# A change to a kernel

A Trainium2 kernel in raw Bass. Each change is traced through the code before it is run; then its result is given, and at the end why.

## The inputs

The reference program's inputs, by name, type and shape:

~~~text
L0_attn_x: float32 [2, 1024, 128]
L0_attn_miu_x: float32 [1, 1, 128]
L0_attn_lambda_: float32 [5, 1, 1, 128]
L0_attn_A_lora: float32 [128, 160]
L0_attn_B_lora: float32 [5, 32, 128]
L0_attn_td_miu: float32 [1, 1, 128]
L0_attn_td_A: float32 [128, 64]
L0_attn_td_B: float32 [64, 128]
L0_attn_u: float32 [2, 64]
L0_attn_Wr: float32 [128, 128]
L0_attn_Wk: float32 [128, 128]
L0_attn_Wv: float32 [128, 128]
L0_attn_Wg: float32 [128, 128]
L0_attn_Wo: float32 [128, 128]
L0_attn_gn_gamma: float32 [128]
L0_attn_gn_beta: float32 [128]
L0_ffn_router_w: float32 [128, 16]
L0_ffn_w1: float32 [16, 128, 256]
L0_ffn_b1: float32 [16, 256]
L0_ffn_w2: float32 [16, 256, 128]
L0_ffn_b2: float32 [16, 128]
L0_c: float32 [2, 128]
L0_wmod: float32 [128, 768]
L1_attn_Wq: float32 [128, 512]
L1_attn_Wk: float32 [128, 512]
L1_attn_Wv: float32 [128, 512]
L1_attn_Wo: float32 [512, 128]
L1_ffn_gate_w: float32 [8, 128]
L1_ffn_w1: float32 [8, 128, 704]
L1_ffn_w2: float32 [8, 704, 128]
L1_ffn_w3: float32 [8, 128, 704]
L1_c: float32 [2, 128]
L1_wmod: float32 [128, 768]
~~~

## The kernel

This version passes the check below. Parts that the changes do not touch are left out, as marked.

~~~python
from contextlib import ExitStack
import numpy as np
import concourse.bass as bass
from concourse import mybir
F32 = mybir.dt.float32
I32 = mybir.dt.int32
U32 = mybir.dt.uint32
ALU = mybir.AluOpType
ACT = mybir.ActivationFunctionType
AX = mybir.AxisListType
P = 128
BATCH, SEQ, C = 2, 1024, 128
CHUNKS = SEQ // P
TILES = BATCH * CHUNKS
LN_EPS = 1e-5
RW_HEADS, RW_DIM = 2, 64
LORA = 32
MIXES = 5
TD_RANK = 64
LEAF = 32
# ... lines 21 to 27 left out
HL_HEADS, HL_DIM = 16, 32
GROUPS = HL_HEADS * HL_DIM // P
HPG = P // HL_DIM
# ... lines 31 to 46 left out
def shape_constants():
# ... lines 48 to 55 left out
    parts["decay_row"] = np.broadcast_to(GAMMA ** (col + 1.0), (P, P))
# ... lines 57 to 79 left out
def bass_adaln_stack(nc, t, out):
    ctx = ExitStack()
    with ctx:
# ... lines 83 to 87 left out
        def cst(name):
            a, b = CONST_AT[name]
            return const[:, a:b]
# ... lines 91 to 97 left out
        bank = [quad[:, i, :] for i in range(4)]
        bank.append(None)
        pair = ctx.enter_context(nc.psum_tensor("pair", [P, 1024], F32))
        bank[4] = ctx.enter_context(nc.psum_tensor("bank6", [P, 512], F32))
        bank.append(ctx.enter_context(nc.psum_tensor("bank7", [P, 512], F32)))
        W1 = {n: sb(f"hla_w{n}", [P, HL_HEADS * HL_DIM]) for n in "qkv"}
        W1["o"] = sb("hla_wo", [P, GROUPS, C])
        s_w1 = sem("s_w1")
        blank = sb("blank", [P, 2, PAY])
        s_fill = sem("s_fill1")
        t["moe1_slots"] = nc.dram_tensor("moe1_slots", (SLOTS1, PAY), F32, kind="Internal").ap()
        t["moe1_out"] = nc.dram_tensor("moe1_out", (2 * BATCH * SEQ + T1, C), F32, kind="Internal").ap()
        t["moe1_w"] = nc.dram_tensor("moe1_w", (E1_LIVE, P, EXPERT1), F32, kind="Internal").ap()
        t["moe0_slots"] = nc.dram_tensor("moe0_slots", (SLOTS, PAY0), F32, kind="Internal").ap()
# ... lines 112 to 128 left out
        with nc.cleanup_on_exit():
            setup_phase(nc, t, const, x_sb, eps_pow, mod_col, mod_row, sbw, bank, cst, W0T, s_w0, mv0, rstd0,
                        blank)
            rwkv_phase(nc, t, const, x_bc, eps_pow, mod_col, mod_row, bank, pair, cst, W0T, s_w0, mv0, rstd0, W1, s_w1,
                       s_w2, sbw[:, 0], h_all, blank, s_fill, router, s_router, gate, s_gate)
        with nc.sbuf_tensor("hT_all", [P, TILES, P], F32) as hT_all:
            with nc.cleanup_on_exit():
                expert_phase(nc, t, const, h_pay, bank + halves, cst, router, s_router, gate, gate_rows, s_gate, yt,
                             weight, s_back)
                layer1_phase(nc, t, const, x_sb, x_bc, eps_pow, sbw[:, 1], mod_col, mod_row, quad, bank, pair, cst,
                             hT_all, W1, s_w1, s_w2, s_fill, gate_rows, yt, weight, s_back, out)
# ... lines 140 to 154 left out
def setup_phase(nc, t, const, x_sb, eps_pow, mod_col, mod_row, sbw, bank, cst, W0T, s_w0, mv, rstd,
                blank):
    with ExitStack() as ctx:
# ... lines 158 to 249 left out
        def _(pe):
            pe.wait_ge(s_silu, 3)
            pe.wait_ge(s_wmod, 16)
            for layer in range(2):
                for n, part in enumerate((0, 1, 3, 4)):
                    at = (layer * 4 + n) * 2
                    last = pe.matmul(bank[0][:, at:at + 2], wmod[:, layer, part * C:(part + 1) * C],
                                     silu_c[:, layer, :], start=True, stop=True)
            last.then_inc(s_cols, 1)
            for layer in range(2):
                for g, part in enumerate((2, 5)):
                    for b in range(BATCH):
                        at = (g * 2 + b) * C
                        pe.matmul(bank[1 + layer][:, at:at + C], silu_c[:, layer, b:b + 1].to_broadcast([P, P]),
                                  wmod[:, layer, part * C:(part + 1) * C], start=True, stop=True)
                for k, part in enumerate((3, 4)):
                    for b in range(BATCH):
                        at = (k * 2 + b) * C
                        last = pe.matmul(bank[3 + layer][:, at:at + C], silu_c[:, layer, b:b + 1].to_broadcast([P, P]),
                                         wmod[:, layer, part * C:(part + 1) * C], start=True, stop=True)
                last.then_inc(s_rows, 1)
def rwkv_phase(nc, t, const, x_bc, eps_pow, mod_col, mod_row, bank, pair, cst, W0T, s_w0, mv, rstd, W1, s_w1, s_w2, sbw,
               h_all, blank, s_fill, router, s_router, gate, s_gate1):
    with ExitStack() as ctx:
# ... lines 274 to 329 left out
        s_r = sem("s_r")
        s_k = sem("s_k")
        s_tot = sem("s_tot")
        s_rc = sem("s_rc")
        s_leafmm = sem("s_leafmm")
        s_prod = sem("s_prod")
        s_leaf = sem("s_leaf")
        s_att = sem("s_att")
        s_off = sem("s_off")
        s_ktT = sem("s_ktT")
        s_ktm = sem("s_ktm")
        s_kv = sem("s_kv")
        s_state = sem("s_state")
        s_gn = sem("s_gn")
        s_grs = sem("s_grs")
        s_yn = sem("s_yn")
        s_zt = sem("s_zt")
        s_z = sem("s_z")
        s_zg = sem("s_zg")
        s_o = sem("s_o")
        s_gate = sem("s_gate")
        s_gated = sem("s_gated")
        s_gT = sem("s_gT")
        s_iter = sem("s_iter")
        h_bc = h_all.rearrange("p (b c) n -> p b c n", b=BATCH)
        nst = sb("nst", [P, BATCH, 6])
        nmv = sb("nmv", [P, BATCH, 2])
        nrstd = sb("nrstd", [P, BATCH])
        s_nst, s_nrstd, s_nmod = sem("s_nst"), sem("s_nrstd"), sem("s_nmod")
        block = ctx.enter_context(nc.Block())
        flat = "p b n -> p (b n)"
        lv = [mm for mm in range(LEVELS)]
        def halves(a, m):
            return a[:, :].rearrange("p (k h e) -> p k h e", h=2, e=1 << m)
        def per(a, m):
            return a[:, :].rearrange("p (k h) -> p k h", h=2)
        def mixed(f):
            at = N if f == 3 else 0
            return bank[(1, 2, 3, 0, 0)[f]][:, at:at + N]
        @block.sync
        def _(sp):
            sp.dma_start(router[:, :], t["L0_ffn_router_w"]).then_inc(s_router, 16)
# ... lines 372 to 378 stand in the diff
            sp.dma_start(staged[:, :, F1:F1 + TAIL1], w1[:, :, MAIN1:F1]).then_inc(s_w2, 16)
            sp.dma_start(staged[:, :, F1 + TAIL1:2 * F1], w1[:, :, 0:MAIN1]).then_inc(s_w2, 16)
            for e in range(E1_LIVE):
                sp.dma_start(t["moe1_w"][e, :, 2 * F1:2 * F1 + MAIN1].rearrange("p (f n) -> p f n", f=FULL1),
                             t["moe_w2"][e, 0:MAIN1, :].rearrange("(f p) n -> p f n", p=P)).then_inc(s_w2, 16)
            sp.dma_start(staged[0:TAIL1, :, 2 * F1 + MAIN1:],
                         t["moe_w2"][:, MAIN1:F1, :].rearrange("e p n -> p e n")).then_inc(s_w2, 16)
            sp.dma_start(staged[TAIL1:P, :, 2 * F1 + MAIN1:],
                         blank[TAIL1:P, 0:1, 0:C].to_broadcast([P - TAIL1, E1_LIVE, C])).then_inc(s_w2, 16)
            slots = t["moe1_slots"].rearrange("(q k p) n -> k p q n", k=2, p=P)
            for k in range(2):
                sp.dma_start(slots[k], blank[:, k:k + 1, :].to_broadcast([P, SLOTS1 // T1, PAY])).then_inc(s_fill, 16)
        LOADS = 16 * len(W0T)
        def start(eng, i):
            if not isinstance(i, int) or i:
                eng.wait_ge(s_state, i * 3)
            eng.wait_ge(s_gT, i + 1)
        def steps(eng, front, step, tail):
            front()
            step(0, 0, True, False)
            for j in range(0, CHUNKS // 2 - 1):
                step(j * 2 + 1, 1, True, True)
                step(j * 2 + 2, 0, True, True)
            step(CHUNKS - 1, 1, False, True)
            for part in tail:
                part(CHUNKS - 1, 1)
        @block.vector
        def _(dve):
            dve.wait_ge(s_w0, LOADS)
            dve.memset(state[:, :, :], 0.0).then_inc(s_zero, 1)
            dve.memset(att[:, :, :], 0.0).then_inc(s_zero, 1)
            dve.memset(hT[:, :, P:P + 1], 0.0).then_inc(s_zero, 1)
            dve.wait_ge(s_zero, 3)
            def norm(n):
                dve.tensor_copy(hT[:, :, 0:1], hT[:, :, P:P + 1]).then_inc(s_xn, 1)
                for b in range(BATCH):
                    dve.tensor_scalar(xn[:, b, :], x_bc[:, b, bass.ds(n, 1), :],
                                      mv[:, bass.ds(n + b * CHUNKS, 1), 0:1], rstd[:, bass.ds(n + b * CHUNKS, 1)],
                                      ALU.subtract, ALU.mult).then_inc(s_xn, 1)
            def lora_input(n):
                dve.wait_ge(s_dxa, n + 1)
                dve.scalar_tensor_tensor(out=xm[:, :, :], in0=dxa[:, :, :], scalar=miu[:, 0:1], in1=hT[:, :, 1:],
# ... lines 421 to 435 left out
            def statistics(n, q):
# ... lines 437 to 439 left out
                dve.nop(nofuse=True)
# ... lines 441 to 453 left out
            def moe_input(n, q):
# ... lines 455 to 458 left out
                dve.nop(nofuse=True)
# ... lines 460 to 527 left out
        def _(pool):
# ... lines 529 to 540 left out
            def deviation(n, q):
                pool.wait_ge(s_gn, n * 8 + 8)
                pool.nop(nofuse=True)
# ... lines 544 to 555 left out
            def moe_deviation(n, q):
                pool.wait_ge(s_nst, n * 4 + 4)
                pool.nop(nofuse=True)
# ... lines 559 to 587 left out
        def _(act):
# ... lines 589 to 603 left out
            def take_k_v(n, q):
                act.wait_ge(s_proj, n * 3 + 1)
                act.activation(kls[q][0][:, :], bank[2][:, 0:N], ACT.Copy).then_inc(s_evac, 1)
                act.activation(vs[q][:, :, :], bank[2][:, N:2 * N].rearrange("p (b n) -> p b n", b=BATCH),
                               ACT.Copy).then_inc(s_evac, 1)
            def take_decay_r_g(n, q):
# ... lines 610 to 614 left out
                act.activation(rls[q][0][:, :], bank[3][:, 0:N], ACT.Copy).then_inc(s_evac, 1)
# ... lines 616 to 627 left out
            def step(i, q, prepare, tail):
                rl, kl = rls[q], kls[q]
                start(act, i)
                for m in lv:
# ... lines 632 to 635 left out
                    act.activation(halves(rl[m + 1], m)[:, :, 0], halves(rl[m], m)[:, :, 0],
                                   ACT.Copy).then_inc(s_rc, 1)
                    act.activation(halves(kl[m + 1], m)[:, :, 1], halves(kl[m], m)[:, :, 1],
                                   ACT.Copy).then_inc(s_rc, 1)
# ... lines 640 to 646 left out
                act.activation(ktm[:, :, :], bank[4][:, 0:N].rearrange("p (b n) -> p b n", b=BATCH),
                               ACT.Copy).then_inc(s_ktm, 1)
# ... lines 649 to 653 left out
                act.activation(att[0:64, :, 64:128], scores[0:64, :, 160:224], ACT.Copy).then_inc(s_off, 1)
                act.activation(att[0:32, :, 32:64], scores[0:32, :, 224:256], ACT.Copy).then_inc(s_off, 1)
                act.activation(att[64:96, :, 96:128], scores[64:96, :, 224:256], ACT.Copy).then_inc(s_off, 1)
# ... lines 657 to 660 left out
        def _(pe):
# ... lines 662 to 667 left out
            def lora(n):
                pe.wait_ge(s_xm, n + 1)
                pe.matmul(bank[1][:, 0:N], a_lora[:, 0:P], xm[:, :, :].rearrange(flat), start=True, stop=True)
                pe.matmul(bank[1][3 * LORA:4 * LORA, N:2 * N], a_lora[:, P:P + LORA], xm[:, :, :].rearrange(flat),
                          start=True, stop=True, tile_position=(0, 3 * LORA)).then_inc(s_lora, 1)
            def mix(n):
# ... lines 674 to 676 left out
                for f in range(4):
                    rows = slice(f * LORA, (f + 1) * LORA)
                    pe.matmul(mixed(f), b_pad[rows, f, :], lh[rows, :], start=True, stop=True,
                              tile_position=(f * LORA, 0))
                rows = slice(3 * LORA, 4 * LORA)
                pe.matmul(mixed(4), b_last[rows, :], lh4[rows, :], start=True, stop=True,
                          tile_position=(3 * LORA, 0)).then_inc(s_mix, 1)
# ... lines 684 to 708 left out
            def leaf_scores(slot, k_op, r_op):
                for u in range(4):
                    h, b = u // 2, u % 2
                    rows = slice(h * RW_DIM, (h + 1) * RW_DIM)
                    for k in range(4):
                        cols = slice(b * P + k * LEAF, b * P + (k + 1) * LEAF)
                        pe.matmul(pair[k * LEAF:(k + 1) * LEAF, u * 256 + slot * LEAF:u * 256 + (slot + 1) * LEAF],
                                  k_op[rows, cols], r_op[rows, cols], start=True, stop=True,
                                  tile_position=(h * RW_DIM, k * LEAF))
# ... lines 718 to 722 left out
            def keep_busy(count, of=4):
                for _ in range(count):
                    pe.matmul(bank[of][:, 0:N], cst("ident"), const[:, 0:N], start=True, stop=True)
# ... lines 726 to 730 left out
            def step(i, q, prepare, tail):
# ... lines 732 to 739 left out
                pe.nop(nofuse=True)
                leaf_scores(0, kd, rd)
                for m in (1, 2, 3, 4):
# ... lines 743 to 745 left out
                    pe.nop(nofuse=True)
# ... lines 747 to 761 left out
                pe.nop(nofuse=True)
                for b in range(BATCH):
                    for k in (0, 2):
                        s0 = b * P + k * LEAF
                        for h in range(RW_HEADS):
                            rows, at = slice(h * RW_DIM, (h + 1) * RW_DIM), (h * BATCH + b) * 256
                            pe.matmul(pair[k * LEAF:(k + 1) * LEAF, at + 224:at + 256],
                                      kl[5][rows, s0:s0 + LEAF], rl[5][rows, s0 + LEAF:s0 + 2 * LEAF], start=True,
                                      stop=True, tile_position=(h * RW_DIM, k * LEAF))
                for b in range(BATCH):
                    for h in range(RW_HEADS):
                        rows, at = slice(h * RW_DIM, (h + 1) * RW_DIM), (h * BATCH + b) * 256
                        last = pe.matmul(pair[0:64, at + 160:at + 224], kl[6][rows, b * P:b * P + 64],
                                         rl[6][rows, b * P + 64:b * P + 128], start=True, stop=True,
                                         tile_position=(h * RW_DIM, 0))
# ... lines 777 to 791 left out
                for b in range(BATCH):
                    pe.matmul(bank[5][:, b * P:(b + 1) * P], rl[7][:, b * P:(b + 1) * P], state[:, b, :],
                              start=True, stop=False, skip_group_check=True)
                    for h in range(RW_HEADS):
                        pe.matmul(bank[5][:, b * P + h * RW_DIM:b * P + (h + 1) * RW_DIM], att[:, h * BATCH + b, :],
                                  v_sb[:, b, h * RW_DIM:(h + 1) * RW_DIM], start=False, stop=True,
                                  skip_group_check=True)
                pe.wait_ge(s_ktm, i + 1)
                for b in range(BATCH):
                    last = pe.matmul(bank[5][:, N + b * P:N + (b + 1) * P], ktm[:, b, :], v_sb[:, b, :], start=True,
                                     stop=True, skip_group_check=True)
# ... lines 803 to 810 left out
def expert_phase(nc, t, const, h_pay, bank, cst, router, s_router, gate, gate_rows, s_gate, yt, weight, s_back):
    with ExitStack() as ctx:
# ... lines 813 to 832 left out
        place = sb("r_place", [P, E0, TILES])
# ... lines 834 to 866 left out
        def _(sp):
            sp.wait_ge(s_zero, 3)
            slots = t["moe0_slots"].rearrange("(q p a) n -> q p (a n)", p=P, a=8)
            for q in range(FILLS):
                sp.dma_start(slots[q], zero[:, :, :].rearrange("p a n -> p (a n)")).then_inc(s_fill, 16)
# ... lines 872 to 932 left out
        def _(act):
            for g in range(NG):
                act.wait_ge(s_xt, g + 1)
                act.activation(hT[g][:, :, :], bank[g][:, :].rearrange("p (k n) -> p k n", k=GROUP),
                               ACT.Copy).then_inc(s_ht, 1)
            act.wait_ge(s_grow, 1)
            act.activation(gate_rows[:, :, :], bank[6][:, 0:E1_LIVE * C].rearrange("p (e n) -> p e n", e=E1_LIVE),
                           ACT.Copy).then_inc(s_growc, 1)
# ... lines 941 to 1085 left out
def layer1_phase(nc, t, const, x_sb, x_bc, eps_pow, sbw, mod_col, mod_row, quad, bank, pair, cst, hT_all, W, s_w1, s_w2,
                 s_fill, gate_rows, yt, weight, s_back, out):
    with ExitStack() as ctx:
# ... lines 1089 to 1092 left out
        PER = BATCH * GROUPS
        UNITS = CHUNKS * PER
        LAST = UNITS - PER
        D = HL_DIM
        H = range(HPG)
        J = range(GROUPS)
        hT = [sb(f"h_hT{b}", [P, P]) for b in range(BATCH)]
        qk = [sb(f"h_qk{k}", [P, 2, P]) for k in range(PER)]
        vt = [sb(f"h_vt{k}", [P, P]) for k in range(PER)]
        kqt = [sb(f"h_kqt{k}", [P, 2, P]) for k in range(PER)]
        kg = [sb(f"h_kg{k}", [P, 2, P]) for k in range(PER)]
        masked = [sb(f"h_masked{k}", [P, HPG, 3 * P]) for k in range(4)]
        aT = [sb(f"h_aT{k}", [P, P]) for k in range(PER)]
        gT = [sb(f"h_gT{k}", [P, P]) for k in range(PER)]
        oT = [sb(f"h_oT{k}", [P, P]) for k in range(PER)]
        states = [sb(f"h_state{k}", [P, 3 * D]) for k in range(PER)]
        added = [sb(f"h_added{b}", [P, C]) for b in range(BATCH)]
        proj, token, left, right = pair[:, 0:512], pair[:, 512:1024], bank[4], bank[5]
        s_zero, s_hT, s_proj, s_qkv = sem("h_s_zero"), sem("h_s_hT"), sem("h_s_proj"), sem("h_s_qkv")
        s_tok, s_kqt, s_ng, s_outc = sem("h_s_tok"), sem("h_s_kqt"), sem("h_s_ng"), sem("h_s_outc")
        s_row, s_mask, s_left, s_gc, s_oc = (sem("h_s_row"), sem("h_s_mask"), sem("h_s_left"), sem("h_s_gc"),
                                             sem("h_s_oc"))
        s_right, s_ac, s_st = sem("h_s_right"), sem("h_s_ac"), sem("h_s_st")
# ... lines 1116 to 1166 left out
        r_rank, r_place, r_slot, r_gap, r_eg, r_cw = (sem("r1_rank"), sem("r1_place"), sem("r1_slot"), sem("r1_gap"),
# ... lines 1168 to 1178 left out
        token_of = [sb(f"f_token{k}", [P, 2], U32) for k in range(2)]
        yg = [sb(f"f_y{k}", [P, 2, C]) for k in range(2)]
        y_last = sb("f_y_last", [P, BATCH, C])
        cw = sb("f_cw", [P, BATCH, E])
        back = [yt[:, 0:ROUTED1 * 2, :].rearrange("p (c k) n -> p c k n", k=2), sb("f_back1", [P, ROUTED1, 2, C])]
        warm = sb("f_warm", [P, 1])
        turned = pair[:, 0:T1]
        acc = [bank[4][:, 0:P], bank[5][:, 0:P]]
        f_x = [sem(f"f_s_x{k}") for k in range(NB)]
        f_w = [sem(f"f_s_w{k}") for k in range(NB)]
        f_turn, f_xT, f_up, f_sa, f_hid = sem("f_s_turn"), sem("f_s_xT"), sem("f_s_up"), sem("f_s_sa"), sem("f_s_hid")
        f_down, f_y, f_tok, f_cw = sem("f_s_down"), sem("f_s_y"), sem("f_s_tok"), sem("f_s_cw")
        f_sent = [sem(f"f_s_sent{k}") for k in range(2)]
        f_back = [sem(f"f_s_back{b}") for b in range(BATCH)]
        f_sum, f_last, f_out, f_blank = sem("f_s_sum"), sem("f_s_last"), sem("f_s_out"), sem("f_s_blank")
        block = ctx.enter_context(nc.Block())
        hT_bc = hT_all[:, :, :].rearrange("p (b c) n -> p b c n", b=BATCH)
        def unit(i, k, d):
            return i + (k + d) // PER, (k + d) % PER
        def live(i, k, d, last=UNITS):
            return not isinstance(i, int) or 0 <= i * PER + k + d < last
        def upto(n, most):
            return min(n, most) if isinstance(n, int) else n
        def filled(i, k):
            return upto(i * PER + k + 2, UNITS + 3)
        def steps(eng, step):
            step(0, -2)
            step(0, -1)
            for i in range(2):
                for k in range(PER):
                    step(i, k)
            for n in range(0, CHUNKS - 3):
                for k in range(PER):
                    step(n + 2, k)
            for k in range(PER + 3):
                step(CHUNKS - 1, k)
        USUAL = {"stats": 3, "normalise": 4, "logits": 5, "top2": 6, "rank": 7, "slots": PER}
        LATEST = {"stats": 3, "normalise": 3, "logits": 4, "top2": 4, "rank": 5, "slots": 6}
        def routed(i, k, part):
            for m in (i - 2, i - 1, i):
                if 0 <= m < ROUTED1 and (i - 1 - m) * PER + k == (LATEST if m == ROUTED1 - 1 else USUAL)[part]:
                    return m
# ... lines 1221 to 1226 stand in the diff
            return 1 if n < 2 * NARROW1 and n % 2 else 2
        def before(n):
            return sum(halves(m) for m in range(n))
        def sent(q, n):
            return 16 * sum(halves(m) for m in range(n) if m % 2 == q)
        def entry(n):
            return WIDE1 + n // 2 if halves(n) == 1 else n // 2 if n < 2 * NARROW1 else n - NARROW1
        def up_bank(n, f):
            return quad[:, block_of(n, f) % 4, :]
        def x_of(n):
            return xT[n % 2] if n < TILES1 else xT_last
        def entering(c, b):
            return bank[b][:, 0:P] if c == 0 else proj[:, 3 * P:4 * P]
        def enters(i, k):
            return (i + 1, k - 3) if k in (3, 4) and 0 <= i < CHUNKS - 1 else None
        COUNT = (CHUNKS - 1, PER - 1)
        LATE = 3
        @block.tensor
        def _(pe):
            def enter(c, b):
                pe.wait_ge(p_xn, c * BATCH + b + 1)
                pe.transpose(entering(c, b), pxn[:, b, :], cst("ident")).then_inc(p_turn, 1)
            for _ in range(5):
                pe.matmul(bank[2][:, 0:2 * P], cst("ident"), const[:, 0:2 * P], start=True, stop=True)
# ... lines 1251 to 1257 stand in the diff
            pe.sem_inc(s_mask, 1)
            pe.sem_inc(s_gc, 1)
            pe.sem_inc(s_oc, 3)
            pe.sem_inc(s_ac, 1)
            def project(i, k):
                now = i * PER + k
                m, q = unit(i, k, 2)
                b, j = q // GROUPS, q % GROUPS
                cols = slice(j * P, (j + 1) * P)
                if j == 0:
                    pe.wait_ge(s_hT, m * BATCH + (b + 1))
                pe.wait_ge(s_qkv, (now + 3) * 2)
                if 0 <= i < CHUNKS - 1 and k in (4, 5):
                    pe.wait_ge(p_hT, (i + 1) * BATCH + k - 3)
                if enters(i, k):
                    enter(*enters(i, k))
                pe.matmul(proj[:, 0:P], W["q"][:, cols], hT[b][:, :], start=True, stop=True)
                pe.matmul(proj[:, P:2 * P], W["k"][:, cols], hT[b][:, :], start=True, stop=True)
                pe.matmul(proj[:, 2 * P:3 * P], hT[b][:, :], W["v"][:, cols], start=True,
                          stop=True).then_inc(s_proj, 1)
            def token_major(i, k):
                now = i * PER + k
                pe.wait_ge(s_kqt, upto((now + 2) * 2, UNITS * 2 + 2))
                pe.wait_ge(s_ng, upto(now + 2, UNITS + 3))
                if k % GROUPS == 3 and live(i, k, -4):
                    pe.wait_ge(s_outc, i * BATCH + (k - 3) // GROUPS)
                last = None
                if live(i, k, 1):
                    q = unit(i, k, 1)[1]
                    pe.wait_ge(s_qkv, (now + 3) * 2)
                    pe.transpose(token[:, 0:P], qk[q][:, 1, :], cst("ident"))
                    last = pe.transpose(token[:, P:2 * P], qk[q][:, 0, :], cst("ident"))
                if live(i, k, -1):
                    q = unit(i, k, -1)[1]
                    pe.wait_ge(s_gc, now + 1)
                    last = pe.transpose(token[:, 2 * P:3 * P], gT[q][:, :], cst("ident"))
                if k % GROUPS == 2 and live(i, k, -3):
                    q = unit(i, k, -3)[1]
                    pe.wait_ge(s_oc, now + 1)
                    for j in J:
                        last = pe.matmul(token[:, 3 * P:4 * P], oT[q - GROUPS + 1 + j][:, :], W["o"][:, j, :],
                                         start=(j == 0), stop=(j == GROUPS - 1))
                if last is not None:
                    last.then_inc(s_tok, 1)
            def products(i, k):
                now = i * PER + k
                pe.wait_ge(s_mask, now + 2)
                last = None
                if live(i, k, 1):
                    q = unit(i, k, 1)[1]
                    for a in range(2):
                        for h in H:
                            last = pe.matmul(quad[:, h, a * P:(a + 1) * P], qk[q][head(h), 1 - a, :],
                                             qk[q][head(h), a, :], start=True, stop=True, tile_position=(h * D, 0))
                if live(i, k, -1):
                    q = unit(i, k, -1)[1]
                    pe.wait_ge(s_ac, now + 1)
                    for h in H:
                        last = pe.matmul(quad[:, h, 2 * P:3 * P], qk[q][head(h), 0, :], aT[q][head(h), :], start=True,
                                         stop=True, tile_position=(h * D, 0))
                if last is not None:
                    last.then_inc(s_row, 1)
# ... lines 1320 to 1350 stand in the diff
                pe.nop(nofuse=True)
                pe.matmul(right[:, 232:240], cst("before"), ohs[:, :, :].rearrange("p b e -> p (b e)"), start=False,
                          stop=False, skip_group_check=True)
                pe.matmul(right[:, 232:240], cst("ones"), cum[:, :, :].rearrange("p b e -> p (b e)"), start=False,
                          stop=True, skip_group_check=True).then_inc(r_rank, 1)
            def from_chunk(i, k):
# ... lines 1357 to 1381 stand in the diff
                        pe.matmul(right[head(h), P:P + 2 * D], kqt[q][:, 0, head(h)], kg[q][:, :, head(h)],
                                  start=False, stop=True, tile_position=(0, h * D), skip_group_check=True)
                    for h in H:
                        last = pe.matmul(right[head(h), P + 2 * D:P + 3 * D], kqt[q][:, 1, head(h)],
                                         vt[q][:, head(h)], start=False, stop=True, tile_position=(0, h * D),
                                         skip_group_check=True)
                if last is not None:
                    last.then_inc(s_right, 1)
            def step(i, k):
                if live(i, k, 2):
                    project(i, k)
                if live(i, k, 1) or live(i, k, -1) or live(i, k, -3):
                    token_major(i, k)
                if (i, k) == COUNT:
                    pe.wait_ge(r_cum, ROUTED1 * 2)
                    pe.matmul(proj[:, 3 * P:3 * P + E], cst("ones"), cum[:, 0, :], start=True,
                              stop=True).then_inc(s_cnt, 1)
                if live(i, k, 1) or live(i, k, -1) or live(i, k, -2):
                    products(i, k)
                if live(i, k, 0) or live(i, k, -2):
                    from_states(i, k)
                    from_chunk(i, k)
            steps(pe, step)
            pe.wait_ge(s_mask, UNITS + 3)
            pe.wait_ge(s_ac, UNITS + 1)
            pe.wait_ge(s_oc, UNITS + 3)
            pe.wait_ge(r_place, (ROUTED1 - 1) * 2 + 1)
            def turn(n):
                pe.wait_ge(f_xT, n)
                if n < TILES1:
                    pe.wait_ge(f_x[n % NB], n // NB * 16 + 16)
                else:
                    pe.wait_ge(r_h, CHUNKS * BATCH)
                for k in range(halves(n)):
                    rows = xg[n % NB][:, k, 0:C] if n < TILES1 else pays[(CHUNKS - 1) % 2][:, k, 0, 0:C]
                    last = pe.transpose(turned[:, k * P:(k + 1) * P], rows, cst("ident"))
                last.then_inc(f_turn, 1)
            def up(n, f):
                w, s = wt[n % NB], halves(n) * P
                if f == 0:
                    pe.wait_ge(f_xT, min(n, TILES1) + 1)
                    pe.wait_ge(f_w[n % NB], n // NB * 16 + 16)
# ... lines 1424 to 1458 left out
                up(n, 5)
            down(NT - 1)
        @block.scalar
        def _(act):
            act.sem_inc(s_x, BATCH)
            def enter(c, b):
                act.wait_ge(p_turn, c * BATCH + b + 1)
                act.activation(hT_all[:, b * CHUNKS + c, :], entering(c, b), ACT.Identity, bias=mod_col[:, 1, 0, b:b + 1],
                               scale=mod_col[:, 1, 1, b:b + 1]).then_inc(p_hT, 1)
            for b in range(BATCH):
                enter(0, b)
            def step(i, k):
                now = i * PER + k
                if live(i, k, 2):
                    q = unit(i, k, 2)[1]
                    act.wait_ge(s_proj, now + 3)
                    act.activation(qk[q][:, :, :], proj[:, 0:2 * P].rearrange("p (k n) -> p k n", k=2),
                                   ACT.Copy).then_inc(s_qkv, 1)
                    act.activation(vt[q][:, :], proj[:, 2 * P:3 * P], ACT.Copy,
                                   scale=cst("decay_inv")[:, 0:1]).then_inc(s_qkv, 1)
                    if enters(i, k):
                        enter(*enters(i, k))
                if live(i, k, 1):
                    q = unit(i, k, 1)[1]
                    act.wait_ge(s_tok, filled(i, k))
                    act.activation(kqt[q][:, :, :], token[:, 0:2 * P].rearrange("p (k n) -> p k n", k=2), ACT.Copy,
                                   scale=GAMMA ** P).then_inc(s_kqt, 1)
                    act.activation(kg[q][:, 0, :], token[:, 0:P], ACT.Copy,
                                   scale=cst("decay_inv")[:, 0:1]).then_inc(s_kqt, 1)
                if live(i, k, -1):
                    q = unit(i, k, -1)[1]
                    act.wait_ge(s_tok, filled(i, k))
                    act.activation(kg[q][:, 1, :], token[:, 2 * P:3 * P], ACT.Copy, scale=-1.0).then_inc(s_ng, 1)
                if k % GROUPS == 2 and live(i, k, -3):
                    m, q = unit(i, k, -3)
                    b = q // GROUPS
                    act.wait_ge(s_tok, filled(i, k))
                    act.wait_ge(s_x, m * BATCH + (b + 1))
                    act.activation(added[b][:, :], token[:, 3 * P:4 * P], ACT.Copy,
                                   scale=cst("decay_out")[:, 0:1]).then_inc(s_outc, 1)
                if live(i, k, 0):
                    act.wait_ge(s_left, now + 1)
# ... lines 1501 to 1508 stand in the diff
            def weigh(m):
                act.wait_ge(r_gap, m + 1)
                act.activation(eg[:, :], gap[:, :], ACT.Exp).then_inc(r_eg, 1)
            steps(act, step)
            act.activation(warm[:, :], cst("ones")[:, 0:1], ACT.Silu)
            def turn(n):
                act.wait_ge(f_turn, n + 1)
                act.activation(x_of(n)[:, 0:halves(n) * P], turned[:, 0:halves(n) * P], ACT.Copy).then_inc(f_xT, 1)
            def silu(n, f):
                g, s = block_of(n, f), halves(n) * P
                act.wait_ge(f_up, g + 1)
                if g >= 3:
                    act.wait_ge(f_hid, g - 2)
                if f < FULL1:
                    act.activation(sa[g % 3][:, 0:s], up_bank(n, f)[:, 0:s], ACT.Silu).then_inc(f_sa, 1)
                else:
                    act.activation(sa[g % 3][0:TAIL1, 0:s], up_bank(n, f)[TAIL1:P, 0:s], ACT.Silu).then_inc(f_sa, 1)
            turn(0)
            for n in range(NT):
                for f in F:
                    silu(n, f)
                    if f == 3 and n < TILES1:
                        turn(n + 1)
                if n == LATE:
                    weigh(CHUNKS - 1)
        @block.vector
        def _(dve):
            for k in range(PER):
                dve.memset(states[k][:, :], 0.0).then_inc(s_zero, 1)
            for q in range(2):
                dve.memset(hid[q][TAIL1:P, FULL1, :], 0.0).then_inc(f_blank, 1)
            dve.memset(lg[:, :, :], -3.0e38).then_inc(s_zero, 1)
            dve.tensor_copy(cum[:, 0, :], cst("base4")).then_inc(s_zero, 1)
            dve.wait_ge(s_zero, PER + 2)
            dve.sem_inc(s_st, PER)
            def join(c):
                for g in (range(1) if c == 0 else range(1, 1 + BATCH)):
                    dve.wait_ge(s_back[g], 16)
                for b in range(BATCH):
                    dve.scalar_tensor_tensor(out=yt_bc[:, b, c, :], in0=yt_bc[:, b, c, :],
                                             scalar=weight[:, b * CHUNKS + c:b * CHUNKS + c + 1],
                                             in1=mod_row[:, 0, 1, b, :], op0=ALU.mult, op1=ALU.mult).then_inc(p_scaled, 1)
# ... lines 1551 to 1567 left out
            def stats(m):
# ... lines 1569 to 1572 left out
                dve.nop(nofuse=True)
# ... lines 1574 to 1592 left out
            def top2(m, count=True):
                dve.wait_ge(r_lg, m * 2 + 2)
                dve.nop(nofuse=True)
                for b in range(BATCH):
                    dve.max(mx[:, b, :], lg[:, b, :]).then_inc(r_mx, 1)
                dve.wait_ge(r_mx, m * 2 + 2)
                dve.nop(nofuse=True)
                for b in range(BATCH):
                    dve.max_index(idx[:, b, :], mx[:, b, :], lg[:, b, :]).then_inc(r_idx, 1)
                dve.tensor_tensor(gap[:, :], mx[:, :, 1], mx[:, :, 0], ALU.subtract).then_inc(r_gap, 1)
                dve.wait_ge(r_idx, m * 2 + 2)
                dve.tensor_copy(idf[:, :, :], idx[:, :, 0:2]).then_inc(r_idf, 1)
                dve.wait_ge(r_idf, m + 1)
                dve.tensor_tensor(oh[:, :, :, :],
                                  cst("iota16")[:, None, None, 0:E].to_broadcast([P, BATCH, 2, E]),
                                  idf[:, :, :, None].to_broadcast([P, BATCH, 2, E]), ALU.is_equal).then_inc(r_oh, 1)
                dve.wait_ge(r_oh, m + 1)
                if not count:
                    return
                dve.tensor_tensor(ohs[:, :, :], oh[:, :, 0, :], oh[:, :, 1, :], ALU.add).then_inc(r_ohs, 1)
                dve.wait_ge(r_ohs, m + 1)
                dve.tensor_tensor(cum[:, 1, :], cum[:, 0, :], ohs[:, 0, :], ALU.add).then_inc(r_cum, 1)
            def ranked(m):
                dve.wait_ge(r_rank, m + 1)
                dve.tensor_tensor(place[:, :, :, :], oh[:, :, :, :],
                                  right[:, 232:240].rearrange("p (b e) -> p b e", b=BATCH)[:, :, None, :]
                                  .to_broadcast([P, BATCH, 2, E]), ALU.mult).then_inc(r_place, 1)
            def slots(m):
                dve.wait_ge(r_place, m * 2 + 1)
                dve.tensor_reduce(place_of[:, :], place[:, :, :, :].rearrange("p b k e -> p (b k) e"), AX.X,
                                  ALU.add).then_inc(r_place, 1)
                dve.tensor_tensor(cum[:, 0, :], cum[:, 1, :], ohs[:, 1, :], ALU.add).then_inc(r_cum, 1)
                dve.wait_ge(r_place, m * 2 + 2)
                if m >= 2:
                    dve.wait_ge(r_sent[m % 2], m // 2 * 64)
                dve.tensor_copy(slots_of[m % 2][:, :], place_of[:, :]).then_inc(r_slot, 1)
            def weights(m):
                pay = pays[m % 2]
                dve.wait_ge(r_eg, m + 1)
                dve.tensor_scalar(den[:, :], eg[:, :], 1.0, None, ALU.add).then_inc(r_cw, 1)
                dve.wait_ge(r_cw, m * 3 + 1)
                dve.reciprocal(pay[:, :, 0, C + 1], den[:, :]).then_inc(r_cw, 1)
                dve.wait_ge(r_cw, m * 3 + 2)
                dve.tensor_tensor(pay[:, :, 1, C + 1], eg[:, :], pay[:, :, 0, C + 1], ALU.mult).then_inc(r_cw, 1)
            def step(i, k):
# ... lines 1638 to 1645 stand in the diff
                if live(i, k, -3, LAST):
                    q = unit(i, k, -3)[1]
                    dve.scalar_tensor_tensor(out=states[q][:, :], in0=states[q][:, :], scalar=GAMMA ** P,
                                             in1=right[:, P:P + 3 * D], op0=ALU.mult, op1=ALU.add).then_inc(s_st, 1)
                if m is not None:
                    slots(m)
                    weights(m)
                close = routed(i, k, "normalise") == ROUTED1 - 1 or routed(i, k, "top2") == ROUTED1 - 1
                for name, part in (("stats", stats), ("normalise", normalise), ("logits", logits), ("top2", top2)):
                    m = routed(i, k, name)
                    if m is not None and (name == "stats" or not close):
                        part(m)
                a = 0 if live(i, k, 1) else 2
                z = 3 if live(i, k, -1) else 2
                if live(i, k, 1) or live(i, k, -1):
                    dve.wait_ge(s_row, now + 2)
                    dve.tensor_tensor(masked[k % 4][:, :, a * P:z * P], quad[:, :, a * P:z * P],
                                      cst("causal")[:, None, a * P:z * P].to_broadcast([P, HPG, (z - a) * P]),
                                      ALU.mult).then_inc(s_mask, 1)
                if 0 <= i < CHUNKS - 1 and k == 1:
                    join(i + 1)
                if 0 <= i < CHUNKS - 1 and k == 2:
                    centred(i + 1)
                if close:
                    for name, part in (("normalise", normalise), ("logits", logits), ("top2", top2)):
                        if routed(i, k, name) is not None:
                            part(ROUTED1 - 1)
                if (i, k) == COUNT:
                    table()
            def table():
                wide, narrow = slice(0, WIDE1), slice(WIDE1, TILES1)
                UNIT = CAP1 // P
                dve.wait_ge(s_cnt, 1)
                dve.tensor_scalar(cnt_i[:, :], proj[0:1, 3 * P:3 * P + E], float(P - 1), None, ALU.add).then_inc(s_tab, 1)
                dve.memset(taken[:, 0:1], 0.0).then_inc(s_tab, 1)
                dve.memset(used[:, E:E + 1], 0.0).then_inc(s_tab, 1)
                dve.wait_ge(s_tab, 1)
                dve.tensor_scalar(cnt_i[:, :], cnt_i[:, :], 7, None, ALU.logical_shift_right).then_inc(s_tab, 1)
                dve.wait_ge(s_tab, 4)
                dve.tensor_scalar(pairs_i[:, :], cnt_i[:, :], 1, None, ALU.logical_shift_right).then_inc(s_tab, 1)
                dve.tensor_copy(ends[:, :], cnt_i[:, :]).then_inc(s_tab, 1)
                dve.wait_ge(s_tab, 5)
# ... lines 1688 to 1710 left out
                for part, of, size in ((wide, pair_ends, WIDE1), (narrow, ends, NARROW1)):
                    dve.tensor_tensor(le[:, part, :], of[:, None, :].to_broadcast([1, size, E]),
                                      cst("iota_tile")[0:1, part, None].to_broadcast([1, size, E]),
# ... lines 1714 to 1800 left out
        def _(pool):
# ... lines 1802 to 1818 left out
            def deviation(m):
                pool.wait_ge(r_st, m * 4 + 4)
                pool.nop(nofuse=True)
# ... lines 1822 to 1829 left out
            def payload(m):
                pay = pays[m % 2]
                pool.wait_ge(r_h, m * BATCH + BATCH)
                pool.nop(nofuse=True)
                pool.tensor_copy(pay[:, :, 1, 0:C], pay[:, :, 0, 0:C]).then_inc(r_pay, 1)
                pool.tensor_scalar(pay[:, :, :, C], pay[:, :, :, C], float(4 * P), None, ALU.add).then_inc(r_pay, 1)
            def ready(m):
# ... lines 1837 to 1839 left out
                pool.nop(nofuse=True)
# ... lines 1841 to 1914 left out
            for b in range(BATCH):
                part = slice(b * CHUNKS, b * CHUNKS + ROUTED1)
# ... lines 1917 to 1923 left out
                pool.tensor_tensor(x_sb[:, part, :], x_sb[:, part, :], back[b][:, :, 0, :], ALU.add).then_inc(f_sum, 1)
# ... lines 1925 to 2015 left out
~~~

## The check

Each version is built for the chip and then run in the instruction-level simulator with its race detector on. The run must end, and the outputs must be finite and agree with the reference within bounds. A version can fail by a data race, a semaphore race, a deadlock, NaN or inf, wrong values, a read of memory that it has not written, or a refusal by the build. The simulator fills memory that was never written with NaN and refuses most reads of bytes that still belong to an earlier tile.

## Change 1, to the kernel above

~~~diff
--- before.py
+++ after.py
@@ -372,7 +372,9 @@
             sp.dma_start(gate[:, :], t["gate_cols"]).then_inc(s_gate1, 16)
             for n in "qkv":
                 sp.dma_start(W1[n][:, :], t["L1_attn_W" + n]).then_inc(s_w1, 16)
-            sp.dma_start(W1["o"][:, :, :], t["L1_attn_Wo"].rearrange("(j p) n -> p j n", p=P)).then_inc(s_w1, 16)
+            turned_wo = t["L1_attn_Wo"].rearrange("(j p) n -> p j n", p=P)
+            sp.dma_start(W1["o"][HL_DIM:P, :, :], turned_wo[0:P - HL_DIM]).then_inc(s_w1, 16)
+            sp.dma_start(W1["o"][0:HL_DIM, :, :], turned_wo[P - HL_DIM:P]).then_inc(s_w1, 16)
             staged = t["moe1_w"].rearrange("e p n -> p e n")
             w1, w3 = t["moe_w1"].rearrange("e p n -> p e n"), t["moe_w3"].rearrange("e p n -> p e n")
             sp.dma_start(staged[:, :, 0:F1], w3).then_inc(s_w2, 16)
@@ -1221,6 +1223,8 @@
             return None
         def head(h):
             return slice(h * D, (h + 1) * D)
+        def beside(h):
+            return (h + 1) % HPG
         def block_of(n, f):
             return n * len(F) + f
         def halves(n):
@@ -1251,7 +1255,7 @@
             for b in range(BATCH):
                 enter(0, b)
             pe.wait_ge(p_hT, BATCH)
-            pe.wait_ge(s_w1, 16 * 4)
+            pe.wait_ge(s_w1, 16 * 5)
             pe.sem_inc(s_qkv, 2)
             pe.sem_inc(s_kqt, 2)
             pe.sem_inc(s_ng, 3)
@@ -1320,31 +1324,27 @@
             def from_states(i, k):
                 now = i * PER + k
                 pe.wait_ge(s_gc, upto(now + 1, UNITS + 1))
+                pe.wait_ge(s_ac, upto(now + 1, UNITS + 1))
                 pe.wait_ge(s_oc, now + 1)
-                if live(i, k, 0):
-                    pe.wait_ge(s_st, now + 1)
+                pe.wait_ge(s_st, upto(now + 6, UNITS))
+                m = routed(i, k, "slots")
+                if m is not None:
+                    pe.wait_ge(r_place, m * 2 + 1)
                 pe.nop(nofuse=True)
-                if live(i, k, 0):
-                    for h in H:
-                        pe.matmul(left[head(h), 0:P], states[k][head(h), 2 * D:3 * D], qk[k][head(h), 1, :],
-                                  start=True, stop=False, tile_position=(h * D, h * D), skip_group_check=True)
-                if live(i, k, -2):
-                    q = unit(i, k, -2)[1]
-                    for part, of in ((2, aT[q][:, :]), (1, qk[q][:, 0, :])):
+                q = unit(i, k, -2)[1]
+                for part in range(2):
+                    if live(i, k, 0):
                         for h in H:
-                            pe.matmul(left[head(h), P:2 * P], states[q][head(h), part * D:(part + 1) * D],
-                                      of[head(h), :], start=(part == 2 and not live(i, k, 0)), stop=False,
+                            pe.matmul(left[head(h), part * P:(part + 1) * P],
+                                      states[k][head(h), (0 if part else 2 * D):(D if part else 3 * D)],
+                                      qk[k][head(h), 1 - part, :], start=(part == 0), stop=False,
                                       tile_position=(h * D, h * D), skip_group_check=True)
-                if live(i, k, 0):
-                    pe.wait_ge(s_ac, now + 1)
-                    pe.wait_ge(s_st, upto(now + 6, UNITS))
-                    m = routed(i, k, "slots")
-                    if m is not None:
-                        pe.wait_ge(r_place, m * 2 + 1)
-                    pe.nop(nofuse=True)
-                    for h in H:
-                        pe.matmul(right[head(h), 0:P], states[k][head(h), 0:D], qk[k][head(h), 0, :], start=True,
-                                  stop=False, tile_position=(h * D, h * D), skip_group_check=True)
+                    if live(i, k, -2):
+                        for h in H:
+                            pe.matmul(right[head(beside(h)), 0:P],
+                                      states[q][head(h), (2 - part) * D:(3 - part) * D],
+                                      qk[q][head(h), 0, :] if part else aT[q][head(h), :], start=(part == 0),
+                                      stop=False, tile_position=(h * D, beside(h) * D), skip_group_check=True)
             def rank(m):
                 pe.wait_ge(r_ohs, m + 1)
                 pe.wait_ge(r_cum, m * 2 + 1)
@@ -1357,25 +1357,25 @@
                 new, old = masked[(k - 1) % 4], masked[(k - 3) % 4]
                 if live(i, k, 0):
                     for h in H:
-                        last = pe.matmul(left[head(h), 0:P], vt[k][:, head(h)], new[:, h, P:2 * P], start=False,
+                        pe.matmul(left[head(h), 0:P], vt[k][:, head(h)], new[:, h, P:2 * P], start=False,
+                                  stop=True, tile_position=(0, h * D), skip_group_check=True)
+                    for h in H:
+                        last = pe.matmul(left[head(h), P:2 * P], kg[k][:, 0, head(h)], new[:, h, 0:P], start=False,
                                          stop=True, tile_position=(0, h * D), skip_group_check=True)
+                    last.then_inc(s_left, 1)
+                last = None
                 if live(i, k, -2):
                     q = unit(i, k, -2)[1]
                     for h in H:
-                        pe.matmul(left[head(h), P:2 * P], vt[q][:, head(h)], new[:, h, 2 * P:3 * P], start=False,
-                                  stop=False, tile_position=(0, h * D), skip_group_check=True)
+                        pe.matmul(right[head(beside(h)), 0:P], vt[q][:, head(h)], new[:, h, 2 * P:3 * P], start=False,
+                                  stop=False, tile_position=(0, beside(h) * D), skip_group_check=True)
                     for h in H:
-                        last = pe.matmul(left[head(h), P:2 * P], kg[q][:, 1, head(h)], old[:, h, 0:P], start=False,
-                                         stop=True, tile_position=(0, h * D), skip_group_check=True)
-                last.then_inc(s_left, 1)
-                last = None
+                        last = pe.matmul(right[head(beside(h)), 0:P], kg[q][:, 1, head(h)], old[:, h, 0:P],
+                                         start=False, stop=True, tile_position=(0, beside(h) * D),
+                                         skip_group_check=True)
                 m = routed(i, k, "rank")
                 if m is not None:
                     rank(m)
-                if live(i, k, 0):
-                    for h in H:
-                        last = pe.matmul(right[head(h), 0:P], kg[k][:, 0, head(h)], new[:, h, 0:P], start=False,
-                                         stop=True, tile_position=(0, h * D), skip_group_check=True)
                 if live(i, k, -2, LAST):
                     q = unit(i, k, -2)[1]
                     for h in H:
@@ -1501,8 +1501,8 @@
                     act.activation(gT[k][:, :], left[:, 0:P], ACT.Copy).then_inc(s_gc, 1)
                 if live(i, k, -2):
                     q = unit(i, k, -2)[1]
-                    act.wait_ge(s_left, now + 1)
-                    act.activation(oT[q][:, :], left[:, P:2 * P], ACT.Copy).then_inc(s_oc, 1)
+                    act.wait_ge(s_right, now - 1)
+                    act.activation(oT[q][:, :], right[:, 0:P], ACT.Copy).then_inc(s_oc, 1)
                 m = routed(i, k, "rank")
                 if m is not None:
                     weigh(m)
@@ -1638,8 +1638,12 @@
                 now = i * PER + k
                 if live(i, k, -1):
                     q = unit(i, k, -1)[1]
-                    dve.wait_ge(s_right, now)
-                    dve.tensor_tensor(aT[q][:, :], right[:, 0:P], cst("decay_row"), ALU.mult).then_inc(s_ac, 1)
+                    dve.wait_ge(s_left, now)
+                    dve.wait_ge(s_gc, now + 1)
+                    dve.tensor_tensor(aT[q][:, :], left[:, P:2 * P], cst("decay_row"), ALU.mult).then_inc(s_ac, 1)
+                if live(i, k, -3, LAST):
+                    dve.wait_ge(s_right, now - 2)
+                    dve.wait_ge(s_oc, now + 1)
                 m = routed(i, k, "slots")
                 if m is not None:
                     ranked(m)
~~~

### Trace

1. The diff, hunk by hunk.
- rwkv sync: the `W1["o"]` load becomes two DMAs, rows 32:128 and 0:32, each adding 16 to `s_w1`.
- `beside(h)` is added.
- The tensor engine waits for `16 * 5` on `s_w1`.
- `from_states`: state products go to `left` (cols 0:P and P:2P) for unit now and to `right` (cols 0:P) for unit now-2. The waits on `s_ac`, `s_st` and `r_place` move to its top.
- `from_chunk`: the decay part goes to `left[P:2P]`, the output part to `right[0:P]`. `s_left` rises only for a live unit now, and `rank` now follows the output part.
- Scalar: `oT` is copied from `right[0:P]` on `s_right >= now - 1`.
- Vector: `aT` is read from `left[P:2P]` with waits on `s_left` and `s_gc`. New waits on `s_right` and `s_oc` stand under `live(i, k, -3, LAST)`.

2. Weight rotation. Is `W["o"]` rotated the same way as `oT`? Rows 32:128 take Wo rows 0:96 of each group, and rows 0:32 take rows 96:128. Head h=0 sits at rows 32:64 and h=3 at 0:32, which is `head(beside(h))`. The output part writes head h to `right[head(beside(h)), 0:P]`, so `oT` and `W["o"]` agree. Three q/k/v loads plus two make 5 × 16 = 80, the waited value. Other waits on `s_w1`, if any, lie in lines left out.

3. Accumulation bits. Does `start=(part == 0)` lose a partial sum? On `left`, head h at part 0 clears bank × quadrant h and writes cols 0:P. Part 1 without start finds cols P:2P clear and overwrites. On `right`, part 0 clears quadrant `beside(h)` and part 1 accumulates on the same columns. The four heads cover all four quadrants, so the later `start=False` writes to `right[.., P:P+3D]` and `right[:, 232:240]` overwrite clean columns. The Trainium skill's PSUM page states the clear as whole bank × quadrants written, and that matches this use. Each quadrant of each bank gets one row tile among the 32-row matmuls: row h for `left` quadrant h, row h for `right` quadrant beside(h). These sums hold.

4. Counts at ordinary steps, with PER = 8, UNITS = 64, LAST = 56.
- `s_left`: PE step n gives n+1. The vector engine at step now waits for now, which is step now-1. At now=64 it needs 64, reached at step 63.
- `s_gc`: starts at 1, and the scalar copy of unit n gives n+2. The vector wait now+1 means unit now-1's `gT` copy is over before the vector engine reads the same `left` bank.
- `s_ac`: starts at 1, and vector step now gives now+1. PE waits for `upto(now + 1, 65)` before overwriting `left`.
- `s_right`: `last` is now set only from step 2, so step n gives n-1. The scalar wait now-1 at now=2 is 1, which matches. The vector wait now-2 at now=3 is 1, also step 2.
- `s_oc`: starts at 3, and scalar step n gives n+2. PE waits for now+1, so step now-1's copy is over.
- `s_st`: starts at 8. Unit now-3 is updated at vector step now, giving now+6, which is the PE wait, capped at 64 = 8+56.

5. Do these waits form a cycle? PE step now needs vector step now's `aT` and state update. Those need PE step now-1 (`s_left`, `s_right`) and scalar step now-1 (`s_gc`, `s_oc`), whose waits name PE step now-1. At now=0 the demands are `s_st` 6 of 8, `s_ac` 1 of 1, `s_oc` 1 of 3. No cycle appears in the printed lines.

6. The `right` bank now has two reading engines: scalar for `oT`, vector for states and for `ranked`. For a usual step the state wait `s_oc >= now + 1` stands ahead of both vector reads, and PE's `s_st` wait holds the next writes back. A usual rank at (m+1)·8+7 is followed by state matmuls, which replace `last`, so `s_right` rises after the rank matmuls. Middle trip m=2: rank at now=31, state unit 29 < 56, so `last` is a state matmul. That closes for these m.

7. The last routed chunk. `weigh(CHUNKS - 1)` is separate and `y_last` holds one chunk, so ROUTED1 is taken as 7; its definition is left out. `routed` then gives m=6 at `LATEST`: rank 5 means i=7, k=5, now=61; slots 6 means now=62. Does the state branch run at now=61? `live(i, k, -2, LAST)` tests 59 < 56: false. So in `from_chunk` at now=61, `last` is the final `right[head(beside(h)), 0:P]` matmul, `rank(6)` is issued after it, and then `last.then_inc(s_right, 1)` attaches to the matmul before the rank.

8. What follows from that. `s_right` reaches 60 when the output part finishes, and scalar step 61 waits for `now - 1` = 60, then reads `right[:, 0:P]`. Meanwhile PE runs `rank(6)`: waits on `r_ohs` 7 and `r_cum` 13, which come from the vector engine, then two matmuls writing `right[:, 232:240]` over all 128 partitions. Does any wait put the scalar read after them, or them after it? The scalar lines name only `s_right`; `rank` names no `s_oc`. The `s_oc >= 63` wait comes at PE step 62, after the rank. So a TensorE write and a ScalarE read of the same bank and all four quadrants are unordered. The Trainium skill's PSUM page says such a pair collides even at disjoint columns. In the old code the `live(i, k, 0)` decay matmuls came after `rank` and carried `s_right`, and scalar never read `right`; both protections went with the change.

9. A second gap in the same place. Vector step 62 runs `ranked(6)` reading `right[:, 232:240]` on `r_rank >= 7`. Its new `s_oc` wait is under `live(i, k, -3, LAST)`, 59 < 56, so skipped. The remaining `s_gc >= 63` covers the `gT` copy of scalar step 61, which precedes the `oT` copy in scalar order. So a VectorE read and a ScalarE read of bank `right` are unordered too, and the skill counts reads against reads.

10. Weighing. The layout, sums and counters are consistent, and no deadlock was found. At now=61 and 62, where the state update has ended but the last rank has not, the `right` bank is touched by two engines with nothing between them. The gap is in the wait structure, whatever the timing. Values may still come out right in simulation, so the race detector's bank rule should be met first: a data race is forecast.

Verdict before the run: it fails with a data race (chance of passing: 8 in 100).

### Result

The version failed with a data race.

~~~text
PsumBankConflict: PSUM bank conflict (core 0): Activation READ(bank7) and the earlier PE WRITE(bank7) both use PSUM bank 7, partitions 0-31, and nothing orders them: the earlier instruction is PE instruction #4961 and engine Activation is only synchronized with PE instructions through #4959.
Prior Instruction I-9364 :  PE Matmult out=[dt.float32@bank7_set+232:[[512, 128], [1, 8]]] in=[dt.float32@g_cum_set:[[8, 128], [1, 8]], dt.float32@const_set+256:[[1536, 128], [1, 128]]] start_tensor_calc=False stop_tensor_calc=True tile_size=(128, 128) tile_position=(0, 0)  update:S[r1_rank]++1
Current Instruction I-11181 : ACT Activation wait:S[h_s_right]>=60 out=[dt.float32@h_oT3_set:[[128, 128], [1, 128]]] in=[dt.float32@bank7_set:[[512, 128], [1, 128]], 0, 1, 0] func=ActivationFunctionType.Copy  update:S[h_s_oc]++1
~~~

## Trying a fix

Steps 8 and 9 found it. PE #4961 is `rank(6)`'s second matmul; the ACT copy waits `h_s_right` >= 60, carried by #4959, the last output matmul of step 61. The output part must follow `rank`, and `ranked(6)` needs the `s_right` and `s_oc` waits too.

~~~diff
--- before.py
+++ after.py
@@ -1365,4 +1365,7 @@
                     last.then_inc(s_left, 1)
                 last = None
+                m = routed(i, k, "rank")
+                if m is not None:
+                    rank(m)
                 if live(i, k, -2):
                     q = unit(i, k, -2)[1]
@@ -1374,7 +1377,4 @@
                                          start=False, stop=True, tile_position=(0, beside(h) * D),
                                          skip_group_check=True)
-                m = routed(i, k, "rank")
-                if m is not None:
-                    rank(m)
                 if live(i, k, -2, LAST):
                     q = unit(i, k, -2)[1]
@@ -1642,5 +1642,6 @@
                     dve.wait_ge(s_gc, now + 1)
                     dve.tensor_tensor(aT[q][:, :], left[:, P:2 * P], cst("decay_row"), ALU.mult).then_inc(s_ac, 1)
-                if live(i, k, -3, LAST):
+                m = routed(i, k, "slots")
+                if live(i, k, -3, LAST) or m is not None:
                     dve.wait_ge(s_right, now - 2)
                     dve.wait_ge(s_oc, now + 1)
~~~

With `rank` ahead of the output part, `s_right` = 60 covers both rank matmuls. At vector step 62 the waits become `s_right` >= 60 and `s_oc` >= 63, both supplied by step 61, so no cycle arises. Columns 232:240 are still cleared first by `from_states`. The rank now holds back the output part, but its inputs come from vector step 60, which needs nothing of it. Left-out lines and a fault hidden behind this one remain the risk. Chance of passing: 82 in 100.

The patched version passed the check.

The run confirms that the version with both hunks passes. The patched version was not run on a chip. The patch cures the fault: the increment again follows the rank matmuls, and at now=62 the vector engine waits for the `oT` copy. No run had the tensor hunk without the vector hunk, so the runs do not prove that the second is needed. That rests on step 9: without it, no wait in the printed lines orders the read in `ranked(6)` against the `oT` copy of scalar step 61. Given up is the chance to run the output part while `rank` waits. The scalar engine is another place to mend the reported conflict: a wait for `r_rank` to reach 7 before the `oT` copy at now=61 would put that copy after both rank matmuls. It was not tried.

## Why change 1 failed

The rule is on the Trainium skill's PSUM page: two engines must not touch one bank × quadrant at the same time, even in different columns. Before the change VectorE alone read `right`, and the decay matmuls carried `s_right` after the rank. The repair rests on the skill's statement that matmuls complete in program order. A chip would be harmed if the two overlap: the page records an error and wrong data for colliding reads.

The trace in hindsight. The forecast was right, and by the real cause. Steps 7 and 8 decided it, and they hold.

Step 7 rested on `ROUTED1` as 7, whose definition is left out. The message supports it by placing the rank conflict at wait 60. Step 9's gap, ScalarE against VectorE at now=62, was not reported, as the run stopped at the first conflict. The patched version closes it with `dve.wait_ge(s_oc, now + 1)` under the wider test, `or m is not None`. Step 5 found no cycle in the failing version, and the patched version, which keeps those waits and adds to them, ran to its end.

To carry over. When a semaphore rides on the last matmul of a conditional group, check, in each iteration where part of the group is skipped, which matmul carries it and whether other writes to that PSUM bank are issued after it with no other wait to order them against the reader, above all when a second engine has just begun reading that bank.
